# A change to a kernel

A Trainium2 kernel in raw Bass. Each change is traced through the code before it is run; then its result is given, and at the end why.

## The inputs

From the reference program:

~~~python
kernel_name = 'mk_decoder_postln_d1_seqx_r8_0944d7'
~~~

The reference program's inputs, by name, type and shape:

~~~text
x: float32 [4, 256, 256]
ctx_1024: float32 [4, 256, 128]
L0_attn_wq: float32 [256, 256]
L0_attn_bq: float32 [256]
L0_attn_wk: float32 [256, 256]
L0_attn_bk: float32 [256]
L0_attn_wv: float32 [256, 256]
L0_attn_bv: float32 [256]
L0_attn_wg: float32 [256, 256]
L0_attn_bg: float32 [256]
L0_attn_wo: float32 [256, 256]
L0_attn_bo: float32 [256]
L0_attn_gn_w: float32 [256]
L0_attn_gn_b: float32 [256]
L0_attn_gamma: float32 [16]
L0_xattn_in_proj_w: float32 [256, 128]
L0_xattn_conv_w: float32 [256, 4]
L0_xattn_conv_b: float32 [256]
L0_xattn_x_proj_w: float32 [40, 256]
L0_xattn_dt_proj_w: float32 [256, 8]
L0_xattn_dt_proj_b: float32 [256]
L0_xattn_A_log: float32 [256, 16]
L0_xattn_D: float32 [256]
L0_ffn_Wg: float32 [8, 256]
L0_ffn_W1: float32 [896, 256]
L0_ffn_W2: float32 [256, 896]
L0_ffn_W3: float32 [896, 256]
L0_ffn_A1: float32 [8, 32, 256]
L0_ffn_B1: float32 [8, 896, 32]
L0_ffn_A2: float32 [8, 32, 896]
L0_ffn_B2: float32 [8, 256, 32]
L0_ffn_A3: float32 [8, 32, 256]
L0_ffn_B3: float32 [8, 896, 32]
~~~

## The kernel

This version passes the check below. Parts that the changes do not touch are left out, as marked.

~~~python
import concourse.bass as bass
from concourse import mybir
from contextlib import ExitStack
B, S, H = 4, 256, 256
P = 128
NT, NH2 = S // P, H // P
HEADS, DH = 16, 16
GH = P // DH
DI, DS, DR, DC = 256, 16, 8, 4
E, R, F = 8, 32, 896
FM = F // P
EPS = 1e-5
NR = 2 * E + 2
# ... lines 14 to 22 stand in the diff
               ("dtb", 2), ("D", 2), ("alog", 2 * DS)):
    VEC[_n] = (_at, _at + _w)
    _at += _w
NVEC = _at
# ... lines 27 to 33 left out
BLOCK = F // 2
BLOCKS = len(SPLIT) * 2 * F // BLOCK
PER_W = 2 * F // BLOCK
FF_PIECES = [("W1",), ("W3",), ("B3",), ("A1", "A3"), ("A2",), ("W2",), ("B2",)]
PER = dict(
    x_in=16, xn_in=16, ctx_in=16, bc_out=16, b_in0=64, b_in1=64, c_in0=64, c_in1=64, y_out=16,
    conv_in=3, conv_step=6, conv_tanh=1, u_ready=1, dbl_ready=1, dt_parts=4, dt_exp=1, dt_log=1, dt_step=4,
    du_ready=1, decay_ready=2 * DS, drive_ready=UNITS, state_ready=UNITS, out_ready=UNITS,
    y_init=2, y_part=UNITS + 1, zT_ready=1,
    q_ready=2, qm_ready=2, qd_ready=1, k_ready=2, gate_lin=2, gate_tanh=1, gate_ready=1, v_ready=4, kd_ready=1,
    kv_ready=1, sc_ready=8, av_done=4, gn_step=12, gn_pow=1, ro_lin=2, ro_ready=1, xb_ready=1,
# ... lines 45 to 50 left out
)
# ... lines 52 to 58 stand in the diff
G_MEAN, G_VAR, G_OUT, G_Z = range(8, 12)
def order(b):
    return (FIRST, SECOND, LATER, LATER)[b]
# ... lines 62 to 64 left out
SPARES = [("V", 3), ("K", 3), ("G", 3), ("V", 2), ("K", 2), ("G", 2)]
# ... lines 66 to 72 left out
XF_BANK_LAST = [1, 0, 2, 0, 2, 2] + [(1, 0, 3, 4)[m % 4] for m, _ in MAIN]
# ... lines 74 to 84 stand in the diff
DOWNS_LAST = {9: (0,), 10: (1,), 11: (2,)}
# ... lines 86 to 95 left out
def decoder_layer(nc, x, xT, ctxT, vec, rows, gamma, wattn, wssm, wdt, wroute, wff, wsp, out):
# ... lines 97 to 100 left out
    AX = mybir.AxisListType
    with ExitStack() as ctx:
        def sb(name, *shape, dtype=f32):
# ... lines 104 to 110 stand in the diff
        bc_dram = nc.dram_tensor("bc_dram", (B, 2 * DS, S), f32, kind="Internal").ap()
        vec_sb = sb("vec_sb", P, NVEC)
        rows_sb = sb("rows_sb", P, 2, H)
        bv_row, bo_row = (rows_sb[:, i, :] for i in range(2))
        wattn_sb = sb("wattn_sb", P, 5, 2, H)
        wq, wk, wv, wg, wo = (wattn_sb[:, i] for i in range(5))
        wssm_sb = sb("wssm_sb", P, DI + 2 * (DR + 2 * DS))
        w_in = wssm_sb[:, 0:DI]
        w_xp = wssm_sb[:, DI:].rearrange("p (j r) -> p j r", j=2)
        wdt_sb = sb("wdt_sb", DR, DI)
        wroute_sb = sb("wroute_sb", P, 2, E)
# ... lines 122 to 127 left out
        def v_(name):
            a, b_ = VEC[name]
            return vec_sb[:, a:b_]
        wsplit = sb("wsplit", P, 2, len(SPLIT), 2, F, dtype=f32r)
        ident = sb("ident", P, P)
        headblk = sb("headblk", P, P)
        headavg = sb("headavg", P, P)
        bgh = sb("bgh", P, 2)
        cwh = sb("cwh", P, 2, DC)
        cbh = sb("cbh", P, 2)
# ... lines 138 to 144 stand in the diff
        xpad = sb("xpad", P, 2, S + DC - 1)
# ... lines 146 to 156 left out
        decay = sb("decay", P, 2, UN, S)
        bT = sb("bT", P, NT, DS)
        ring = sb("ring", P, RING, UN, S)
        dt_pos = ring[:, 3]
# ... lines 161 to 163 left out
        xT_sb = sb("xT_sb", P, 2, S)
# ... lines 165 to 167 left out
        parity = sb("parity", P, 2)
# ... lines 169 to 174 left out
        vpad = sb("vpad", P, NT, 2, H)
        kv = sb("kv", P, 2, P)
        sc = sb("sc", P, 2, 4, P)
        kd = sc[:, 0, 0:2].rearrange("p a i -> p (a i)")
        gst = sb("gst", P, 2, 6)
        gmv = sb("gmv", P, 2, 2)
        geps = sb("geps", P, 2, 2)
# ... lines 182 to 216 left out
        t1 = sb("t1", P, NT)
# ... lines 218 to 224 stand in the diff
        b3_raw = [ap.rearrange("p k t -> p (k t)") for ap in (keep[:], xsum[:], cv[:], u[:])]
# ... lines 226 to 246 left out
        gen = [ps(f"gen{i}", P, 512) for i in range(2)]
        xf = [ps(f"xf{i}", P, 2, S) for i in range(2)]
        a2p = [ps(f"a2p{i}", P, 2, S) for i in range(2)]
        ret = ps("ret", P, 2, S)
        acc = ps("acc", P, 2, S)
# ... lines 252 to 256 left out
        drives = [xf[0], xf[1], a2p[1]]
        dub = [brow[:, 0], brow[:, 1], crow[:, 0], crow[:, 1]]
# ... lines 259 to 266 stand in the diff
            sem[n] = ctx.enter_context(nc.semaphore(n))
        block = ctx.enter_context(nc.Block())
        def raw_block(w, c):
            return b3_raw[c][:, 0:BLOCK] if w == 3 else raw[w % 2][:, c * BLOCK:(c + 1) * BLOCK]
        def gen_at(b, i):
            return i % 2 if i < g_sc(b) + 8 else 0
# ... lines 273 to 280 left out
        def need(eng, name, b, n):
            value = (GEN_BASE[b] if name == "gen_filled" else b * PER[name]) + n
            if value > 0:
                eng.wait_ge(sem[name], value + (name in GIVEN))
# ... lines 285 to 294 left out
        def of(ap, b):
            return ap[b]
        def v3(ap, n):
            return ap.rearrange("p (t n) -> p t n", n=n)
        def batches(eng, first, stage):
            first(0, 1)
            for b in range(1, B):
                stage(b, b - 1, b + 1 if b + 1 < B else None)
# ... lines 303 to 336 stand in the diff
                            sp.wait_ge(sem["duT_filled"], 1)
                            sp.wait_ge(sem["bT_filled"], 1)
                            need(sp, "y_init", 0, 2)
                            for c in range(PER_W):
                                sp.dma_start(b3_raw[c][:, 0:BLOCK], wsp[3][:, c * BLOCK:(c + 1) * BLOCK]
                                             ).then_inc(sem["w_rawb"], 16)
# ... lines 343 to 346 left out
                        sp.dma_start(wff_sb[:, a:z], wff[:, a:z]).then_inc(sem["w_ff"], 16)
# ... lines 348 to 375 left out
            def spread(b):
                need(sp, "dbl_ready", b, 1)
                sp.dma_start(of(bc_dram, b), dbl[DR:, :]).then_inc(sem["bc_out"], 16)
                need(sp, "bc_out", b, 16)
                for c in range(DS // UN):
# ... lines 381 to 386 left out
                    sp.dma_start(crow[:, c % 2], of(bc_dram, b)[DS + c * UN:DS + (c + 1) * UN].partition_broadcast(P)
                                 ).then_inc(sem[f"c_in{c % 2}"], 16)
# ... lines 389 to 395 stand in the diff
                    spill()
                need(sp, "r1_ready", b - 1, 1)
                sp.dma_start(xn_sb[:], of(x, b)).then_inc(sem["xn_in"], 16)
# ... lines 399 to 401 left out
# ... lines 402 to 408 stand in the diff
# ... lines 409 to 414 left out
# ... lines 415 to 429 stand in the diff
            pool.memset(spread_raw, 0.0).then_inc(pc, 1)
            pool.wait_ge(pc, 8)
            pool.affine_select(out=blk, in_=blk, compare_op=ALU.is_ge, fill=0.0, base=DH - 1,
                               pattern=[[DH, GH], [0, DH]], channel_multiplier=-1).then_inc(pc, 1)
            pool.memset(vpad[:], 0.0).then_inc(pc, 1)
# ... lines 435 to 446 left out
            def drive_unit(b, i):
# ... lines 448 to 454 left out
                pool.tensor_tensor(ring[:, i % RING], du[:, j].unsqueeze(1).broadcast_to([P, UN, S]),
                                   brow[:, c % 2], ALU.mult).then_inc(sem["drive_ready"], 1)
            def times_c(b, i):
# ... lines 458 to 460 left out
# ... lines 461 to 466 stand in the diff
                pool.wait_ge(sem[name], at + c + 1)
                pool.tensor_tensor(wflat[:, 1, w, cs], raw_block(w, c), wflat[:, 0, w, cs], ALU.subtract
                                   ).then_inc(sem["w_low"], 1)
# ... lines 470 to 480 stand in the diff
                need(pool, ready, b, n)
                pool.tensor_tensor(dst[:], src[:], mhalf[:], ALU.pow).then_inc(sem[done], 1)
            def first_times_c(b, i):
# ... lines 484 to 488 left out
                pool.tensor_tensor(unit, unit, first_c[:, c * UN:(c + 1) * UN], ALU.mult).then_inc(sem["out_ready"], 1)
            def gated(b):
                need(pool, "ro_lin", b, 2)
# ... lines 492 to 499 stand in the diff
# ... lines 500 to 513 left out
                    pool.tensor_tensor(du[:], delta[:], u[:], ALU.mult).then_inc(sem["du_ready"], 1)
# ... lines 515 to 555 left out
            pool.wait_ge(pc, CONSTS)
# ... lines 557 to 566 stand in the diff
                    need(act, "dt_step", b, 4)
                to = decay_of(b, i)
                if b == 0 or i not in BANKED:
                    need(act, "state_ready", b, {9: 4, 12: 5, 14: 10}.get(i, max(i - 1, 0)) if b > 0 else max(i - 1, 0))
                elif i == BANKED[0]:
                    need(act, "sc_ready", b, 8)
                else:
                    need(act, "out_ready", b, max(k for k in BANKED if k < i) + 1)
                if b > 0 and i in BANKED:
                    act.activation(to[:, :, 0:1], mhalf[:].unsqueeze(2), ACT.Copy, scale=0.0)
                for n in range(UN):
                    s_ = c * UN + n
                    act.activation(to[:, n, 1:], delta[:, j, 1:], ACT.Exp, scale=nega[:, j, s_:s_ + 1]
                                   ).then_inc(sem["decay_ready"], 1)
            def bank(b, name):
                i = g_sc(b) + G_Z if name == "Z" else order(b).index(name)
                need(act, "gen_filled", b, i + 1)
                return v3(gen[gen_at(b, i)][:], S)
# ... lines 585 to 592 stand in the diff
                need(act, "conv_step", b, 6)
                act.activation(cth, cv[:], ACT.Tanh).then_inc(sem["conv_tanh"], 1)
            def queries(b):
                g = bank(b, "Q")
                need(act, "qd_ready", b, 0)
# ... lines 598 to 604 stand in the diff
                g = bank(b, "DBL")
                need(act, "bc_out", b, 0)
                act.activation(dbl[:], g[0:DR + 2 * DS, 0], ACT.Copy).then_inc(sem["dbl_ready"], 1)
            def positive(b, g):
                for j in range(2):
                    act.activation(dt_pos[:, j], g[:, j], ACT.Relu, bias=v_("dtb")[:, j:j + 1]).then_inc(sem["dt_parts"], 1)
            def softplus(b):
                softplus_exp(b)
                softplus_log(b)
            def softplus_exp(b):
# ... lines 615 to 622 stand in the diff
                need(act, "dt_exp", b, 1)
# ... lines 624 to 630 stand in the diff
                for t in range(2):
                    act.activation(glin[:, t], g[:, t], ACT.Identity, bias=bgh[:, t:t + 1], scale=0.5
                                   ).then_inc(sem["gate_lin"], 1)
# ... lines 634 to 654 left out
            def masked(b, t):
                if b > 0:
                    need(act, "gen_filled", b - 1, g_sc(b - 1) + 8)
                if b == 1 and t == 0:
                    act.wait_ge(sem["k_out"], 32)
                    act.wait_ge(sem["g_out"], 32)
                need(act, "q_ready", b, t + 1)
                for a in range(2):
                    last = act.activation(qm[:, t, a], q_sb[:, t], ACT.Copy, scale=parity[:, a:a + 1])
                last.then_inc(sem["qm_ready"], 1)
            def split_high(w, c):
                if c == 0:
                    if w == 3:
                        act.wait_ge(sem["w_rawb"], 16 * PER_W)
                    else:
                        act.wait_ge(sem["w_raw0"], 32)
                act.activation(wflat[:, 0, w, c * BLOCK:(c + 1) * BLOCK], raw_block(w, c), ACT.Copy
                               ).then_inc(sem["act_high"], 1)
            def fetch(w):
                act.wait_ge(sem["w_low"], PER_W)
                act.dma_start(raw[w % 2], wsp[w]).then_inc(sem[f"w_raw{w % 2}"], 16)
            def rates(b):
                act.wait_ge(sem["bT_filled"], 1)
                act.activation(bT[:], bT_ps[:, 0, 0:NT * DS].rearrange("p (t n) -> p t n", t=NT), ACT.Copy
                               ).then_inc(sem["bT_ready"], 1)
# ... lines 680 to 711 left out
            def z_input(b, r1):
                normed(b, r1, x1, "r1_shift", "x1_ready")
                need(act, "x1_ready", b, 2)
# ... lines 715 to 742 stand in the diff
# ... lines 743 to 760 left out
                act.wait_ge(sem["w_low"], 3 * PER_W)
# ... lines 762 to 802 left out
                act.wait_ge(sem["w_low"], BLOCKS - PER_W + 1)
                act.wait_ge(sem["dve_low"], PER_W - 1)
# ... lines 805 to 863 left out
        def _(pe):
            def mm(o, l, r, **kw):
                return pe.matmul(o, l, r, skip_group_check=True, **kw)
# ... lines 867 to 888 left out
            def gen_bank(b, name, n):
                i = order(b).index(name)
# ... lines 891 to 901 stand in the diff
                    need(pe, "sc_ready", 0, 8)
                    need(pe, "ro_lin", 0, 2 * s)
                elif SPARES[s - 2][0] == "K":
# ... lines 905 to 930 left out
                last.then_inc(sem["gen_filled"], 1)
# ... lines 932 to 936 left out
                last.then_inc(sem["gen_filled"], 1)
            def rates(b):
                need(pe, "u_ready", b, 1)
                for t in range(NT):
                    for j in range(2):
                        last = mm(bT_ps[:, 0, t * DS:(t + 1) * DS], u[:, j, t * P:(t + 1) * P], w_xp[:, j, DR:DR + DS],
                                  start=(j == 0), stop=(j == 1))
                last.then_inc(sem["bT_filled"], 1)
# ... lines 945 to 962 left out
            def step_size(b):
                g = gen_bank(b, "DT", S)
                need(pe, "dbl_ready", b, 1)
                for j in range(2):
# ... lines 967 to 977 stand in the diff
                for t in range(2):
# ... lines 979 to 992 stand in the diff
                              start=(first and t == 0), stop=last)
                return done
            def start_y(b, fb):
# ... lines 996 to 1001 stand in the diff
# ... lines 1002 to 1007 left out
            def base(fb, n):
# ... lines 1009 to 1015 stand in the diff
                    for t in range(2):
                        for i, (wp, xp) in enumerate(PARTS):
# ... lines 1018 to 1029 left out
                        pe.wait_ge(sem["act_high"], 2 * PER_W)
                        pe.wait_ge(sem["w_low"], BLOCKS - PER_W + 1)
                        pe.wait_ge(sem["dve_low"], PER_W - 1)
# ... lines 1033 to 1061 left out
            def scores(b, r):
                t = r // 2
                if r == 0:
                    keys_in(pe, b)
                need(pe, "qm_ready", b, t + 1)
                for k in range(2):
                    gen_free(b, g_sc(b) + 2 * r + k)
                for chunk in range(2):
                    cs = slice(chunk * P, (chunk + 1) * P)
                    for k in range(2):
                        i, w = 2 * r + k, 2 * (r % 2) + k
                        rows = slice(32 * w, 32 * w + 32)
                        done = mm(gen[gen_at(b, g_sc(b) + i)][:, chunk * S:(chunk + 1) * S].rearrange("p (a i) -> p a i", a=2),
                                  kT[rows, t, cs], qm[rows, t, :, cs], start=True, stop=True)
                        if chunk == 1:
                            done.then_inc(sem["gen_filled"], 1)
# ... lines 1078 to 1110 left out
                last.then_inc(sem["gen_filled"], 1)
# ... lines 1112 to 1115 left out
                   ).then_inc(sem["gen_filled"], 1)
# ... lines 1117 to 1119 left out
                mm(gen[gen_at(b, g_sc(b) + G_VAR)][:, 0:2], headavg[:], gsq[:], start=True, stop=True).then_inc(sem["gen_filled"], 1)
            def attention_out(b):
# ... lines 1122 to 1127 left out
                last.then_inc(sem["gen_filled"], 1)
            def expert_inputs(half, w):
                for t in range(2):
                    for k in range(2):
# ... lines 1132 to 1162 stand in the diff
                    else:
                        add_states(b, i - 1)
                    if i == 5:
                        group_mean(b)
# ... lines 1167 to 1172 stand in the diff
                    if i == 14:
# ... lines 1174 to 1192 left out
                pe.wait_ge(sem["w_route"], 16)
# ... lines 1194 to 1219 left out
                pe.wait_ge(sem["w_ff"], 16 * len(FFW))
# ... lines 1221 to 1315 left out
            batches(pe, first, stage)
# ... lines 1317 to 1339 stand in the diff
                    i = order(b).index(i)
                else:
                    i = g_sc(b) + i
# ... lines 1343 to 1356 stand in the diff
                dve.wait_ge(sem["spare_filled"], s + 1)
# ... lines 1358 to 1361 left out
                for t in range(NT):
                    for p_ in range(2):
                        dve.tensor_tensor(pairs(vpad[:, t, p_])[:, :, p_], pairs(spare_ps[s % 2][:, t])[:, :, p_],
                                          pairs(bv_row)[:, :, p_], ALU.add).then_inc(sem["spare_v_ready"], 1)
# ... lines 1366 to 1372 stand in the diff
                        dve.tensor_tensor(pairs(vpad[:, t, p_])[:, :, p_], pairs(g[:, t])[:, :, p_],
                                          pairs(bv_row)[:, :, p_], ALU.add).then_inc(sem["v_ready"], 1)
            def token_keys(b):
                g = bank(b, "KN", H)
# ... lines 1377 to 1385 stand in the diff
                need(dve, "dt_step", b, 1)
                dve.tensor_tensor(dt_w[:], dt_e, dt_w[:], ALU.subtract).then_inc(sem["dt_step"], 1)
            def step_sum(b):
                step_add(b)
                step_last(b)
            def step_add(b):
                need(dve, "dt_step", b, 2)
                need(dve, "dt_log", b, 1)
                dve.tensor_tensor(dt_w[:], dt_w[:], dt_ln[:], ALU.add).then_inc(sem["dt_step"], 1)
            def step_last(b):
                need(dve, "dt_step", b, 3)
# ... lines 1397 to 1404 stand in the diff
                dve.scalar_tensor_tensor(gate[:], gth[:], 1.0, glin_of(b)[:], ALU.add, ALU.mult).then_inc(sem["gate_ready"], 1)
# ... lines 1406 to 1423 left out
            def decayed(b, i):
                need(dve, "gen_filled", b, g_sc(b) + i + 1)
                need(dve, "av_done", b, i // 2)
                dve.tensor_tensor(sc[:, i % 2].rearrange("p (c a) i -> p c a i", c=2),
                                  gen[gen_at(b, g_sc(b) + i)][:].rearrange("p (c a i) -> p c a i", c=2, a=2),
                                  dmask[:, 2 * i:2 * i + 2].unsqueeze(1).broadcast_to([P, 2, 2, P]),
                                  ALU.mult).then_inc(sem["sc_ready"], 1)
# ... lines 1431 to 1464 left out
            def first_scan(b, i):
# ... lines 1466 to 1470 left out
                dve.tensor_tensor_scan(flat(ring[:, i % RING]), flat(decay[:, i % 2]), flat(drives[i % 3][:]), 0.0,
# ... lines 1472 to 1497 stand in the diff
# ... lines 1498 to 1544 left out
                dve.wait_ge(sem["w_low"], BLOCKS - PER_W + 1)
# ... lines 1546 to 1610 left out
            def split_high(w, c):
                if c == 0:
                    dve.wait_ge(sem[f"w_raw{w}"], 16)
                dve.tensor_copy(wflat[:, 0, w, c * BLOCK:(c + 1) * BLOCK], raw_block(w, c)
                                ).then_inc(sem[HIGH_SEM[w][0]], 1)
# ... lines 1616 to 1620 left out
                                  ).then_inc(sem["dve_low"], 1)
# ... lines 1622 to 1740 left out
def kernel(**inputs):
# ... lines 1742 to 1751 left out
    vecs = np.concatenate([cols(g(n)) for n in ("attn_bq", "attn_bk", "attn_bg", "attn_gn_w", "attn_gn_b", "xattn_conv_w",
                                                "xattn_conv_b", "xattn_dt_proj_b", "xattn_D", "xattn_A_log")], axis=1)
    rows = np.stack([g("attn_bv"), g("attn_bo")])
    wattn = np.concatenate([cols(g(n)) for n in ("attn_wq", "attn_wk", "attn_wv", "attn_wg", "attn_wo")], axis=1)
    wssm = np.concatenate([flatT(g("xattn_in_proj_w")), cols(flatT(g("xattn_x_proj_w")))], axis=1)
# ... lines 1757 to 1760 left out
    arrays = {
# ... lines 1762 to 1768 stand in the diff
# ... lines 1769 to 1775 left out
~~~

## The check

Each version is built for the chip and then run in the instruction-level simulator with its race detector on. The run must end, and the outputs must be finite and agree with the reference within bounds. A version can fail by a data race, a semaphore race, a deadlock, NaN or inf, wrong values, a read of memory that it has not written, or a refusal by the build. The simulator fills memory that was never written with NaN and refuses most reads of bytes that still belong to an earlier tile.

## Change 1, to the kernel above

~~~diff
--- before.py
+++ after.py
@@ -14,9 +14,9 @@
 UN = 2
 UNITS = 2 * DS // UN
 RING = 4
-SKEW = 16
-MASKS = 16 * (P // SKEW + 2)
 CONSTS = 18 + E
+EYE, PADDED, BLOCKED = 3, 2, 9
+MASKS = HEADS + 2
 VEC = {}
 _at = 0
 for _n, _w in (("bq", 2), ("bk", 2), ("bg", 2), ("gnw", 2), ("gnb", 2), ("cw", 2 * DC), ("cb", 2),
@@ -52,7 +52,8 @@
 GIVEN = ("xs_used", "xsum_ready", "r3_ready", "a2_ready", "xs_ready", "s_ready", "q3_ready", "y_out")
 READ = dict(IN=("conv_in", 3), Q=("q_ready", 2), K=("k_ready", 2), V=("v_ready", 4), DBL=("dbl_ready", 1),
             KN=("kd_ready", 1), DT=("dt_parts", 4), GATE=("gate_lin", 2), KV=("kv_ready", 1))
-FIRST = ("IN", "Q", "DBL", "DT", "K", "V", "KN", "GATE", "KV")
+FIRST = ("IN", "Q", "DBL", "DT", "KN")
+H_K, H_V, H_G, H_KV = range(1, 5)
 SECOND = ("IN", "Q", "DBL", "DT", "K", "V", "KN", "KV")
 LATER = ("IN", "Q", "DBL", "DT", "KN", "KV")
 GEN_END = [("sc_ready", i + 1) for i in range(8)] + [("gn_step", 6), ("gn_step", 9), ("r1_ready", 1), ("zT_ready", 1)]
@@ -74,11 +75,11 @@
 FILLED_LAST = (0, 1, 4, 5)
 def xf_bank(fb, i):
     return (XF_BANK_LAST if fb == B - 1 else XF_BANK)[i]
-HIGH_DVE = {1: (1, 0), 2: (1, 1), 3: (1, 2), 4: (1, 3)}
+HIGH_DVE = {2: (1, 0), 3: (1, 1), 4: (1, 2), 5: (1, 3)}
 HIGH_ACT = {5: (3, 0), 6: (3, 1), 7: (3, 2), 8: (3, 3), 9: (2, 0), 10: (2, 1), 11: (2, 2), 12: (2, 3)}
-LOW_POOL = {0: (0, 2), 1: (0, 3), 2: (1, 0), 3: (1, 1), 4: (1, 2), 5: (1, 3),
+LOW_POOL = {0: (0, 2), 1: (0, 3), 3: (1, 0), 4: (1, 1), 5: (1, 2), 6: (1, 3),
             8: (3, 0), 9: (3, 1), 10: (3, 2), 11: (3, 3), 12: (2, 0)}
-HIGH_SEM = {0: ("dve_high", 0), 1: ("dve_high", PER_W), 2: ("act_high", PER_W), 3: ("act_high", 0)}
+HIGH_SEM = {0: ("pool_high", 0), 1: ("dve_high", 0), 2: ("act_high", PER_W), 3: ("act_high", 0)}
 SCANS = [[], [0], [1], [2], [3, 4], [5, 6], [7], [8, 9], [10], [11, 12], [13, 14], [15], [], []]
 SUMS = [[], [], [], [0], [1, 2], [3, 4], [5], [6, 7], [8], [9, 10], [11], [12], [13, 14], [15]]
 DOWNS = {9: (0,), 10: (1, 2), 11: (3,), 12: (4,)}
@@ -104,7 +105,6 @@
             return ctx.enter_context(nc.sbuf_tensor(name, list(shape), dtype))
         def ps(name, *shape):
             return ctx.enter_context(nc.psum_tensor(name, list(shape), f32))
-        pow_dram = nc.dram_tensor("pow_dram", (HEADS, SKEW, 2 * P), f32, kind="Internal").ap()
         k_dram = nc.dram_tensor("k_dram", (2, P, 2, S), f32, kind="Internal").ap()
         g_dram = nc.dram_tensor("g_dram", (2, P, 2, S), f32, kind="Internal").ap()
         v_dram = nc.dram_tensor("v_dram", (2, P, NT, 2, H), f32, kind="Internal").ap()
@@ -138,7 +138,8 @@
         nega = sb("nega", P, 2, DS)
         slots8 = sb("slots8", P, E)
         mhalf = sb("mhalf", P, 2)
-        gamma_sb = sb("gamma_sb", HEADS, 1)
+        gamma_b = sb("gamma_b", P, HEADS)
+        gamma_c = sb("gamma_c", P, 2)
         dmask = sb("dmask", P, HEADS, P)
         qdec = sb("qdec", P, 2, P)
         ctx_sb = sb("ctx_sb", P, S)
@@ -218,7 +219,6 @@
         t2 = sb("t2", P, NT)
         top = sb("top", P, NT, 2)
         keep = sb("keep", P, NT, H)
-        powrow = keep[0:HEADS, 0]
         xsum = sb("xsum", P, 2, S)
         work = sb("work", P, 14 * S)
         raw = [work[:, i * 2 * F:(i + 1) * 2 * F] for i in range(2)]
@@ -259,8 +259,8 @@
         first_c = am[:].bitcast(f32).rearrange("p a k n t -> p (a k n) t")
         wflat = wsplit[:].rearrange("p q w t f -> p q w (t f)")
         sem = {n: ctx.enter_context(nc.semaphore(n)) for n in PER}
-        for n in ("w_vec", "w_rows", "w_gamma", "w_attn", "w_ssm", "w_dt", "w_route", "w_ff", "pow_out", "mask_in",
-                  "pool_const", "dve_const", "act_const", "pow_step", "spread_const", "w_raw0", "w_raw1", "w_rawb", "act_high", "dve_high", "w_low", "dve_low", "c_first0", "c_first1",
+        for n in ("w_vec", "w_rows", "w_gamma", "w_decay", "w_q", "w_k", "w_v", "w_g", "w_o", "w_ssm", "w_dt", "w_route", "w_ff", "eye_filled", "mask_ready", "head_filled", "pool_high",
+                  "pool_const", "dve_const", "act_const", "spread_const", "w_raw0", "w_raw1", "w_rawb", "act_high", "dve_high", "w_low", "dve_low", "c_first0", "c_first1",
                   "bT_filled", "bT_ready", "duT_filled", "dub_ready",
                   "gen_filled", "g1_filled", "x_spare2", "x_spare3", "spare_filled", "spare_k_ready", "spare_g_ready",
                   "spare_v_ready", "k_out", "g_out", "v_out", "k_back", "g_back", "v_back"):
@@ -303,34 +303,34 @@
             stage(None, B - 1, None)
         @block.sync
         def _(sp):
+            def attention_weight(i, name):
+                sp.dma_start(wattn_sb[:, i], wattn[:, i * 2 * H:(i + 1) * 2 * H].rearrange("p (k n) -> p k n", k=2)
+                             ).then_inc(sem[name], 16)
+            sp.dma_start(vec_sb[:], vec).then_inc(sem["w_vec"], 16)
+            sp.dma_start(wssm_sb[:], wssm).then_inc(sem["w_ssm"], 16)
+            attention_weight(0, "w_q")
+            sp.dma_start(xT_sb[:], xT[0]).then_inc(sem["x_in"], 16)
+            attention_weight(1, "w_k")
+            attention_weight(2, "w_v")
+            sp.dma_start(wdt_sb[:], wdt).then_inc(sem["w_dt"], 16)
             for name in GIVEN:
                 sp.sem_inc(sem[name], 1)
-            sp.dma_start(vec_sb[:], vec).then_inc(sem["w_vec"], 16)
-            sp.dma_start(ctx_sb[:], ctxT[0]).then_inc(sem["ctx_in"], 16)
-            sp.dma_start(wssm_sb[:], wssm).then_inc(sem["w_ssm"], 16)
-            sp.dma_start(gamma_sb[:], gamma).then_inc(sem["w_gamma"], 16)
-            sp.dma_start(wdt_sb[:], wdt).then_inc(sem["w_dt"], 16)
-            sp.dma_start(xT_sb[:], xT[0]).then_inc(sem["x_in"], 16)
-            sp.dma_start(wattn_sb[:], wattn).then_inc(sem["w_attn"], 16)
             sp.dma_start(rows_sb[:], rows.partition_broadcast(P)).then_inc(sem["w_rows"], 16)
+            attention_weight(3, "w_g")
             sp.dma_start(xn_sb[:], x[0]).then_inc(sem["xn_in"], 16)
-            sp.wait_ge(sem["pow_step"], 9)
-            sp.dma_start(pow_dram, powrow.unsqueeze(1).broadcast_to([HEADS, SKEW, 2 * P])).then_inc(sem["pow_out"], 16)
-            def masks():
-                sp.wait_ge(sem["pow_out"], 16)
-                for k in range(0, P, SKEW):
-                    sp.dma_start(dmask[k:k + SKEW],
-                                 bass.AP(tensor=pow_dram.tensor, offset=P - 1 - k,
-                                         ap=[[2 * P - 1, SKEW], [2 * P * SKEW, HEADS], [1, P]])).then_inc(sem["mask_in"], 16)
-                for t in range(2):
-                    sp.dma_start(qdec[:, t], bass.AP(tensor=pow_dram.tensor, offset=t * GH * 2 * P * SKEW + P,
-                                                     ap=[[2 * P * SKEW, GH], [2 * P, DH], [1, P]])).then_inc(sem["mask_in"], 16)
-                sp.dma_start(wroute_sb[:], wroute).then_inc(sem["w_route"], 16)
+            attention_weight(4, "w_o")
+            sp.dma_start(wroute_sb[:], wroute).then_inc(sem["w_route"], 16)
+            def first_rows():
+                need(sp, "bc_out", 0, 16)
+                for k, (s0, s1) in enumerate(((0, 2 * UN), (2 * UN, DS))):
+                    sp.dma_start(first_c[:, s0:s1], of(bc_dram, 0)[DS + s0:DS + s1].partition_broadcast(P)
+                                 ).then_inc(sem[f"c_first{k}"], 16)
             def feed_forward_weights(piece):
                 for name in FF_PIECES[piece]:
                     if name in SPLIT:
                         i = SPLIT.index(name)
                         if i == 1:
+                            first_rows()
                             sp.wait_ge(sem["spread_const"], 1)
                         if i == 3:
                             sp.wait_ge(sem["c_first0"], 16)
@@ -389,7 +389,10 @@
             def reload(b):
                 need(sp, "gen_filled", b - 1, order(b - 1).index("IN") + 1)
                 sp.dma_start(ctx_sb[:], of(ctxT, b)).then_inc(sem["ctx_in"], 16)
-                need(sp, "gen_filled", b - 1, order(b - 1).index(("GATE", "V", "Q")[b - 1]) + 1)
+                if b == 1:
+                    sp.wait_ge(sem["head_filled"], H_G)
+                else:
+                    need(sp, "gen_filled", b - 1, order(b - 1).index((None, "V", "Q")[b - 1]) + 1)
                 sp.dma_start(xT_sb[:], of(xT, b)).then_inc(sem["x_in"], 16)
                 if b == 1:
                     spare_inputs()
@@ -402,7 +405,6 @@
             def store(fb):
                 need(sp, "y_ready", fb, 2)
                 sp.dma_start(of(out, fb), yo[:]).then_inc(sem["y_out"], 16)
-            masks()
             for piece in range(len(FF_PIECES)):
                 feed_forward_weights(piece)
             reload(1)
@@ -415,15 +417,15 @@
         @block.gpsimd
         def _(pool):
             pc = sem["pool_const"]
-            pool.memset(powrow, 0.0).then_inc(sem["pow_step"], 1)
+            pool.memset(ident[:], 0.0).then_inc(pc, 1)
             pool.memset(xpad[:], 0.0).then_inc(pc, 1)
-            pool.memset(ident[:], 0.0).then_inc(pc, 1)
+            pool.wait_ge(pc, 1)
+            pool.affine_select(out=ident[:], in_=ident[:], compare_op=ALU.not_equal, fill=1.0, base=0,
+                               pattern=[[-1, P]], channel_multiplier=1).then_inc(pc, 1)
             pool.memset(headblk[:], 1.0).then_inc(pc, 1)
             pool.memset(mhalf[:], -0.5).then_inc(pc, 1)
             pool.memset(decay[:], 0.0).then_inc(pc, 1)
-            pool.wait_ge(pc, 5)
-            pool.affine_select(out=ident[:], in_=ident[:], compare_op=ALU.not_equal, fill=1.0, base=0,
-                               pattern=[[-1, P]], channel_multiplier=1).then_inc(pc, 1)
+            pool.wait_ge(pc, 4)
             blk = headblk[:].rearrange("p (g r) -> p g r", r=DH)
             pool.affine_select(out=blk, in_=blk, compare_op=ALU.is_ge, fill=0.0, base=0,
                                pattern=[[-DH, GH], [0, DH]], channel_multiplier=1).then_inc(pc, 1)
@@ -461,6 +463,10 @@
                 need(pool, "out_ready", b, i)
                 unit = ring[:, i % RING]
                 pool.tensor_tensor(unit, unit, crow[:, c % 2], ALU.mult).then_inc(sem["out_ready"], 1)
+            def split_high(c):
+                if c == 0:
+                    pool.wait_ge(sem["w_raw0"], 16)
+                pool.tensor_copy(wflat[:, 0, 0, c * BLOCK:(c + 1) * BLOCK], raw_block(0, c)).then_inc(sem["pool_high"], 1)
             def split_low(w, c):
                 cs = slice(c * BLOCK, (c + 1) * BLOCK)
                 name, at = HIGH_SEM[w]
@@ -470,11 +476,12 @@
             def decayed_queries(b):
                 need(pool, "q_ready", b, 2)
                 if b == 0:
-                    pool.wait_ge(sem["mask_in"], MASKS)
-                    pool.wait_ge(sem["w_rows"], 16)
+                    pool.wait_ge(sem["mask_ready"], MASKS)
                 pool.tensor_tensor(qd[:], q_sb[:, :, P:], qdec[:], ALU.mult).then_inc(sem["qd_ready"], 1)
             def bias(b):
                 need(pool, "xn_in", b, 16)
+                if b == 0:
+                    pool.wait_ge(sem["w_rows"], 16)
                 pool.tensor_tensor(xb[:], xn_sb[:], bo_row.unsqueeze(1).broadcast_to([P, NT, H]), ALU.add
                                    ).then_inc(sem["xb_ready"], 1)
             def root(b, src, dst, ready, n, done):
@@ -492,8 +499,14 @@
                 need(pool, "gate_ready", b, 1)
                 pool.tensor_tensor(ro[:], rlin[:], gate[:], ALU.mult).then_inc(sem["ro_ready"], 1)
             def first(b, nb):
+                need(pool, "u_ready", b, 1)
+                bias(b)
+                split_high(0)
+                split_high(1)
                 decayed_queries(b)
-                bias(b)
+                need(pool, "du_ready", b, 1)
+                split_high(2)
+                split_high(3)
                 split_low(0, 0)
                 split_low(0, 1)
                 for i in range(UNITS):
@@ -557,10 +570,15 @@
             batches(pool, first, stage)
         @block.scalar
         def _(act):
+            act.dma_start(gamma_b[:], gamma.partition_broadcast(P)).then_inc(sem["w_gamma"], 16)
+            act.dma_start(ctx_sb[:], ctxT[0]).then_inc(sem["ctx_in"], 16)
+            for t in range(2):
+                act.dma_start(gamma_c[:, t:t + 1], bass.AP(tensor=gamma.tensor, offset=t * GH, ap=[[1, GH], [0, DH], [1, 1]])
+                              ).then_inc(sem["w_decay"], 16)
             act.wait_ge(sem["w_vec"], 16)
             act.activation(nega[:], v_("alog").rearrange("p (j n) -> p j n", j=2), ACT.Exp).then_inc(sem["act_const"], 1)
             act.wait_ge(sem["dve_const"], 3)
-            act.wait_ge(sem["pool_const"], 1)
+            act.wait_ge(sem["pool_const"], PADDED)
             def decays(b, i):
                 j, c = i % 2, i // 2
                 if i == 0:
@@ -585,8 +603,9 @@
             def conv_input(b):
                 g = bank(b, "IN")
                 need(act, "drive_ready", b, 0)
-                act.activation(xpad[:, :, DC - 1:], g, ACT.Copy).then_inc(sem["conv_in"], 1)
                 for j in range(2):
+                    if j == 1:
+                        act.activation(xpad[:, :, DC - 1:], g, ACT.Copy).then_inc(sem["conv_in"], 1)
                     act.activation(cv[:, j], g[:, j], ACT.Identity, bias=cbh[:, j:j + 1],
                                    scale=cwh[:, j, DC - 1:DC]).then_inc(sem["conv_in"], 1)
             def conv_tanh(b):
@@ -598,7 +617,11 @@
                 for t in range(2):
                     act.activation(q_sb[:, t], g[:, t], ACT.Identity, bias=v_("bq")[:, t:t + 1]).then_inc(sem["q_ready"], 1)
             def keys(b):
-                g = bank(b, "K")
+                if b == 0:
+                    act.wait_ge(sem["head_filled"], H_K)
+                    g = xf[1]
+                else:
+                    g = bank(b, "K")
                 for t in range(2):
                     act.activation(kT[:, t], g[:, t], ACT.Identity, bias=v_("bk")[:, t:t + 1]).then_inc(sem["k_ready"], 1)
             def low_rank(b):
@@ -615,8 +638,6 @@
                 g = bank(b, "DT")
                 for j in range(2):
                     act.activation(dt_abs[:, j], g[:, j], ACT.Abs, bias=v_("dtb")[:, j:j + 1]).then_inc(sem["dt_parts"], 1)
-                if b == 0:
-                    positive(b, g)
                 need(act, "dt_parts", b, 2)
                 act.activation(dt_e, dt_abs[:], ACT.Exp, scale=-1.0).then_inc(sem["dt_exp"], 1)
             def softplus_log(b):
@@ -624,7 +645,8 @@
                 act.activation(dt_ln[:], dt_e, ACT.Ln, bias=1.0).then_inc(sem["dt_log"], 1)
             def gate_linear(b):
                 if b == 0:
-                    g = bank(b, "GATE")
+                    act.wait_ge(sem["head_filled"], H_G)
+                    g = acc
                 else:
                     g = ret
                     act.wait_ge(sem["g1_filled"], 1)
@@ -715,28 +737,24 @@
                 act.activation(zth[:], x1[:], ACT.Tanh, scale=0.5).then_inc(sem["z_tanh"], 1)
             def first(b, nb):
                 conv_input(b)
+                queries(b)
+                act.wait_ge(sem["dve_const"], 5)
+                masked(b, 0)
                 conv_tanh(b)
-                queries(b)
+                masked(b, 1)
+                keys(b)
                 low_rank(b)
                 need(act, "dbl_ready", b, 1)
                 act.dma_start(of(bc_dram, b), dbl[DR:, :]).then_inc(sem["bc_out"], 16)
+                softplus(b)
                 rates(b)
-                softplus(b)
-                keys(b)
                 act.wait_ge(sem["pool_const"], CONSTS)
                 act.activation(spreadw[:].rearrange("q i p -> q (i p)"), spread_raw, ACT.Copy).then_inc(sem["spread_const"], 1)
                 act.activation(le[:, 0, 0:2], mhalf[:], ACT.Exp).then_inc(sem["act_const"], 1)
-                need(act, "bc_out", b, 16)
-                for k, (s0, s1) in enumerate(((0, 2 * UN), (2 * UN, DS))):
-                    act.dma_start(first_c[:, s0:s1], of(bc_dram, b)[DS + s0:DS + s1].partition_broadcast(P)
-                                  ).then_inc(sem[f"c_first{k}"], 16)
-                act.wait_ge(sem["dve_const"], 5)
+                decays(b, 0)
                 drive_columns(b, 0)
-                decays(b, 0)
+                decays(b, 1)
                 gate_linear(b)
-                masked(b, 0)
-                decays(b, 1)
-                masked(b, 1)
                 drive_columns(b, 1)
                 decays(b, 2)
                 start_y(b)
@@ -891,11 +909,12 @@
                 gen_free(b, i)
                 return v3(gen[gen_at(b, i)][:], n)
             def project(b, name, w):
-                g = gen_bank(b, name, S)
+                project_to(gen_bank(b, name, S), w).then_inc(sem["gen_filled"], 1)
+            def project_to(g, w):
                 for t in range(2):
                     for k in range(2):
                         last = mm(g[:, t], w[:, k, t * P:(t + 1) * P], xT_sb[:, k], start=(k == 0), stop=(k == 1))
-                last.then_inc(sem["gen_filled"], 1)
+                return last
             def spare(s):
                 kind, b = SPARES[s]
                 if s < 2:
@@ -967,11 +986,12 @@
                     last = mm(g[:, j], wdt_sb[:, j * P:(j + 1) * P], dbl[0:DR, :], start=True, stop=True)
                 last.then_inc(sem["gen_filled"], 1)
             def token_values(b):
-                g = gen_bank(b, "V", H)
+                values_to(gen_bank(b, "V", H)).then_inc(sem["gen_filled"], 1)
+            def values_to(g):
                 for t in range(NT):
                     for k in range(2):
                         last = mm(g[:, t], xT_sb[:, k, t * P:(t + 1) * P], wv[:, k], start=(k == 0), stop=(k == 1))
-                last.then_inc(sem["gen_filled"], 1)
+                return last
             def token_keys(b):
                 g = gen_bank(b, "KN", H)
                 keys_in(pe, b)
@@ -979,14 +999,18 @@
                     last = pe.transpose(g[:, 0, t * P:(t + 1) * P], kT[:, t, 0:P], ident[:])
                 last.then_inc(sem["gen_filled"], 1)
             def chunk_state(b):
-                g = gen_bank(b, "KV", P)
+                if b == 0:
+                    need(pe, "k_ready", b, 2)
+                    g, filled = xf[1], "head_filled"
+                else:
+                    g, filled = gen_bank(b, "KV", P), "gen_filled"
                 need(pe, "kd_ready", b, 1)
                 values_in(pe, b)
                 for t in range(2):
                     for p_ in range(2):
-                        last = mm(g[:, t], kd[:, t * P:(t + 1) * P], vpad[:, 0, p_, t * P:(t + 1) * P],
+                        last = mm(g[:, t, 0:P], kd[:, t * P:(t + 1) * P], vpad[:, 0, p_, t * P:(t + 1) * P],
                                   start=(p_ == 0), stop=(p_ == 1))
-                last.then_inc(sem["gen_filled"], 1)
+                last.then_inc(sem[filled], 1)
             def flip_add(cols, src, first, last):
                 for t in range(NT):
                     done = mm(acc[:, t, cols], src[:, t * P:(t + 1) * P], ident[:], is_transpose=True,
@@ -996,6 +1020,8 @@
                 need(pe, "y_init", b, 2)
                 if fb is not None:
                     need(pe, "aml_ready", fb, 4)
+                else:
+                    need(pe, "gate_lin", b, 2)
                 for j in range(2):
                     last = flip_add(slice(j * P, (j + 1) * P), yT[:, j], j == 0, False)
                 last.then_inc(sem["y_part"], 1)
@@ -1009,7 +1035,8 @@
                 m, k = MAIN[n]
                 xf_free(fb, X_MAIN + n)
                 if n == 0:
-                    pe.wait_ge(sem["dve_high"], 2 * PER_W)
+                    pe.wait_ge(sem["pool_high"], PER_W)
+                    pe.wait_ge(sem["dve_high"], PER_W)
                     pe.wait_ge(sem["w_low"], 2 * PER_W)
                     need(pe, "xl_ready", fb, 1)
                 for half in range(2):
@@ -1132,31 +1159,38 @@
                         last = mm(a2p[half][:, t], w[:, k, t * P:(t + 1) * P], x2T[:, k], start=(k == 0), stop=(k == 1))
                 last.then_inc(sem["a_filled"], 1)
             def first(b, nb):
+                pe.wait_ge(sem["pool_const"], EYE)
+                pe.transpose(xf[0][:, 0, 0:P], ident[:], ident[:]).then_inc(sem["eye_filled"], 1)
                 pe.wait_ge(sem["w_ssm"], 16)
                 context(b)
-                pe.wait_ge(sem["w_attn"], 16)
+                pe.wait_ge(sem["w_q"], 16)
                 need(pe, "x_in", b, 16)
                 project(b, "Q", wq)
+                pe.wait_ge(sem["w_k"], 16)
+                project_to(xf[1], wk).then_inc(sem["head_filled"], 1)
+                pe.wait_ge(sem["w_v"], 16)
+                values_to(ret).then_inc(sem["head_filled"], 1)
                 low_rank(b)
-                rates(b)
                 pe.wait_ge(sem["w_dt"], 16)
                 step_size(b)
-                project(b, "K", wk)
-                token_values(b)
-                pe.wait_ge(sem["pool_const"], CONSTS)
+                rates(b)
                 token_keys(b)
-                project(b, "GATE", wg)
+                scores(b, 0)
+                pe.wait_ge(sem["w_g"], 16)
+                project_to(acc, wg).then_inc(sem["head_filled"], 1)
+                chunk_state(b)
                 flip_inputs(b)
+                pe.wait_ge(sem["mask_ready"], MASKS)
                 drive(b, 0)
+                need(pe, "kv_ready", b, 1)
                 drive(b, 1)
-                chunk_state(b)
                 for i in range(UNITS):
                     if i > 0 and i + 2 < UNITS:
                         drive(b, i + 2)
-                    if 1 <= i <= 4:
-                        values(b, i - 1)
                     if i < 4:
-                        scores(b, i)
+                        values(b, i)
+                    if i < 3:
+                        scores(b, i + 1)
                     if i == 0:
                         drive(b, 2)
                         start_y(b, None)
@@ -1167,6 +1201,7 @@
                     if i == 6:
                         group_var(b)
                     if i == 9:
+                        pe.wait_ge(sem["w_o"], 16)
                         attention_out(b)
                     if i in SPARE_STEP:
                         spare(SPARE_STEP[i])
@@ -1317,23 +1352,28 @@
         @block.vector
         def _(dve):
             dc = sem["dve_const"]
-            dve.wait_ge(sem["w_gamma"], 16)
-            dve.wait_ge(sem["pow_step"], 1)
-            one = P - 1
-            dve.memset(powrow[:, one:one + 1], 1.0)
-            dve.tensor_copy(powrow[:, one + 1:one + 2], gamma_sb[:]).then_inc(sem["pow_step"], 1)
-            known = 1
-            while known < P:
-                dve.wait_ge(sem["pow_step"], 2 + known.bit_length() - 1)
-                dve.tensor_scalar(powrow[:, one + 1 + known:one + 1 + 2 * known], powrow[:, one + 1:one + 1 + known],
-                                  powrow[:, one + known:one + known + 1], None, ALU.mult).then_inc(sem["pow_step"], 1)
-                known *= 2
             dve.wait_ge(sem["w_vec"], 16)
             dve.tensor_scalar(bgh[:], v_("bg"), 0.5, None, ALU.mult).then_inc(dc, 1)
             dve.tensor_scalar(cwh[:].rearrange("p j k -> p (j k)"), v_("cw"), 0.5, None, ALU.mult).then_inc(dc, 1)
             dve.tensor_scalar(cbh[:], v_("cb"), 0.5, None, ALU.mult).then_inc(dc, 1)
+            def masks(h0, h1):
+                for h in range(h0, h1):
+                    dve.tensor_tensor_scan(dmask[:, h], gamma_b[:, h:h + 1].broadcast_to([P, P]), xf[0][:, 0, 0:P], 0.0,
+                                           ALU.mult, ALU.add).then_inc(sem["mask_ready"], 1)
+            def query_decays():
+                dve.wait_ge(sem["w_decay"], 32)
+                for t in range(2):
+                    dve.tensor_tensor_scan(qdec[:, t], gamma_c[:, t:t + 1].broadcast_to([P, P]), geps[:, 0, 0:1].broadcast_to([P, P]), 1.0,
+                                           ALU.mult, ALU.add).then_inc(sem["mask_ready"], 1)
+            dve.wait_ge(sem["w_gamma"], 16)
+            dve.wait_ge(sem["eye_filled"], 1)
+            masks(0, 6)
             dve.wait_ge(sem["act_const"], 1)
             dve.tensor_scalar(nega[:], nega[:], -1.0, None, ALU.mult).then_inc(dc, 1)
+            dve.wait_ge(sem["pool_const"], BLOCKED)
+            dve.tensor_reduce(parity[:], headblk[:].rearrange("p (w a d) -> p a d w", a=2, d=DH)[:, :, 0], AX.X, ALU.add
+                              ).then_inc(dc, 1)
+            masks(6, 8)
             dve.wait_ge(dc, 4)
             def bank(b, i, n):
                 if isinstance(i, str):
@@ -1343,14 +1383,17 @@
                 need(dve, "gen_filled", b, i + 1)
                 return v3(gen[gen_at(b, i)][:], n)
             def conv(b):
-                need(dve, "conv_in", b, 3)
                 for k in range(DC - 1):
                     for j in range(2):
                         i = 2 * k + j
+                        if k == 0:
+                            need(dve, "conv_in", b, 2 + j)
                         if i >= 2:
                             need(dve, "conv_step", b, i - 1)
                         dve.scalar_tensor_tensor(cv[:, j], xpad[:, j, k:k + S], cwh[:, j, k:k + 1], cv[:, j],
                                                  ALU.mult, ALU.add).then_inc(sem["conv_step"], 1)
+                if b == 0:
+                    masks(8, 10)
                 need(dve, "conv_tanh", b, 1)
                 dve.scalar_tensor_tensor(u[:], cth, 1.0, cv[:], ALU.add, ALU.mult).then_inc(sem["u_ready"], 1)
             def spare_values(s):
@@ -1366,7 +1409,11 @@
             def token_values(b):
                 if b == 1:
                     dve.wait_ge(sem["v_out"], 32)
-                g = bank(b, "V", H)
+                if b == 0:
+                    dve.wait_ge(sem["head_filled"], H_V)
+                    g = ret
+                else:
+                    g = bank(b, "V", H)
                 pairs = lambda ap: ap.rearrange("p (w a d) -> p w a d", a=2, d=DH)
                 for t in range(NT):
                     for p_ in range(2):
@@ -1377,9 +1424,13 @@
                 heads = lambda ap: ap.rearrange("p (h d) -> p h d", d=DH)
                 dve.tensor_tensor(heads(kd), heads(g[:, 0]), dmask[:, :, P - 1:P].broadcast_to([P, HEADS, DH]), ALU.mult
                                   ).then_inc(sem["kd_ready"], 1)
-            def step_size(b):
-                step_small(b)
-                step_sum(b)
+            def positive(b):
+                need(dve, "gen_filled", b, order(b).index("DT") + 1)
+                need(dve, "dt_parts", b, 2)
+                g = v3(gen[gen_at(b, order(b).index("DT"))][:], S)
+                for j in range(2):
+                    dve.tensor_scalar(dt_pos[:, j], g[:, j], v_("dtb")[:, j:j + 1], 0.0, ALU.add, ALU.max
+                                      ).then_inc(sem["dt_parts"], 1)
             def step_small(b):
                 need(dve, "dt_exp", b, 1)
                 dve.tensor_scalar(dt_w[:], dt_e, 1.0, -1.0, ALU.add, ALU.add).then_inc(sem["dt_step"], 1)
@@ -1397,8 +1448,12 @@
                 need(dve, "dt_parts", b, 4)
                 dve.tensor_tensor(delta[:], dt_w[:], dt_pos[:], ALU.add).then_inc(sem["dt_step"], 1)
             def chunk_state(b):
-                g = bank(b, "KV", P)
-                dve.tensor_tensor(kv[:], g[:, 0:2], headblk[:].unsqueeze(1).broadcast_to([P, 2, P]), ALU.mult
+                if b == 0:
+                    dve.wait_ge(sem["head_filled"], H_KV)
+                    g = xf[1][:, :, 0:P]
+                else:
+                    g = bank(b, "KV", P)[:, 0:2]
+                dve.tensor_tensor(kv[:], g, headblk[:].unsqueeze(1).broadcast_to([P, 2, P]), ALU.mult
                                   ).then_inc(sem["kv_ready"], 1)
             def gate_silu(b):
                 need(dve, "gate_tanh", b, 1)
@@ -1472,26 +1527,26 @@
                                        ALU.mult, ALU.add).then_inc(sem["state_ready"], 1)
             def first(b, nb):
                 conv(b)
+                masks(10, HEADS)
+                dve.wait_ge(sem["mask_ready"], HEADS)
+                token_keys(b)
+                positive(b)
                 step_small(b)
                 dve.wait_ge(sem["w_rows"], 16)
                 dve.wait_ge(sem["pool_const"], CONSTS)
-                dve.tensor_reduce(parity[:], headblk[:].rearrange("p (w a d) -> p a d w", a=2, d=DH)[:, :, 0], AX.X, ALU.add
-                                  ).then_inc(dc, 1)
                 token_values(b)
                 step_sum(b)
                 need(dve, "dt_step", b, 4)
                 dve.tensor_tensor(du[:], delta[:], u[:], ALU.mult).then_inc(sem["du_ready"], 1)
-                dve.wait_ge(sem["mask_in"], MASKS)
-                token_keys(b)
-                for c in range(PER_W):
-                    split_high(0, c)
+                query_decays()
+                chunk_state(b)
+                decayed(b, 0)
+                decayed(b, 1)
                 for i in range(UNITS):
                     first_scan(b, i)
-                    if i == 0:
-                        chunk_state(b)
-                    if 1 <= i <= 4:
-                        decayed(b, 2 * i - 2)
-                        decayed(b, 2 * i - 1)
+                    if i < 3:
+                        decayed(b, 2 * i + 2)
+                        decayed(b, 2 * i + 3)
                     if i == 5:
                         group_stats(b)
                     if i == 6:
@@ -1762,7 +1817,7 @@
         "x": x.reshape(B, NT, P, H).transpose(0, 2, 1, 3),
         "xT": x.transpose(0, 2, 1).reshape(B, 2, P, S).transpose(0, 2, 1, 3),
         "ctxT": a["ctx_1024"].transpose(0, 2, 1),
-        "vec": vecs, "rows": rows, "gamma": g("attn_gamma").reshape(HEADS, 1), "wattn": wattn, "wssm": wssm,
+        "vec": vecs, "rows": rows, "gamma": g("attn_gamma").reshape(HEADS), "wattn": wattn, "wssm": wssm,
         "wdt": flatT(g("xattn_dt_proj_w")), "wroute": cols(flatT(g("ffn_Wg"))), "wff": wff,
         "wsp": np.stack([cols(m) for m in (flatT(g("ffn_W1")), flatT(g("ffn_W3")), lora(g("ffn_B1")), lora(g("ffn_B3")))]),
     }
~~~

### Trace

1. Diff, in order.
   - Constants: `SKEW` goes; `EYE, PADDED, BLOCKED = 3, 2, 9`; `MASKS = 18`.
   - `FIRST` shrinks from 9 to 5 fills; `H_K..H_KV` = 1..4.
   - `HIGH_DVE`, `LOW_POOL` and `HIGH_SEM` shift.
   - `pow_dram`, `gamma_sb` and `powrow` go; `gamma_b` and `gamma_c` come. Semaphores change.
   - SP: split attention weights, `first_rows`, reload wait.
   - Pool: reordered constants, `split_high`, new `first`.
   - ACT: DMAs at the top, conv order, K from `xf[1]`, gate from `acc`.
   - PE: eye in `xf[0]`, K and KV in `xf[1]`, V in `ret`, gate in `acc`.
   - DVE: scans build the masks; it also takes `positive`.
   - Host: `gamma` becomes 1-D.

2. Pool counts. The order is ident 1, xpad 2, `wait 1`, select 3, headblk 4, mhalf 5, decay 6, `wait 4`, blk 7, spread_raw 8, `wait 8`, second blk 9. That matches EYE=3, PADDED=2 and BLOCKED=9. Increments come from one FIFO engine, so `wait 1` means ident and `wait 4` means headblk. `CONSTS` keeps its total because one ident, one xpad and one select remain.

3. Mask values. Partition k of the eye holds 1 at column k. The scan gives state = gamma*state + eye: 0 before k, 1 at k, gamma^(i-k) after. The old table read offset `P-1-k+i`, the same power. `kd` reads column 127, gamma^(127-k), unchanged. For `qdec` the start is 1.0, so column 0 is gamma and column i is gamma^(i+1); the old offset `P` also gave gamma^1. `gamma_c` repeats heads t*8..t*8+7 sixteen times each, 128 values. `w_decay` reaches 32 after two DMAs, and the wait is 32.

4. Does `geps[:, 0, 0:1]` hold zero? Its writer is in left-out lines. DVE has passed `wait_ge(pool_const, CONSTS)` before `query_decays`. The shape matches `gmv` (mean, var), which suggests [0, EPS], but the printed lines do not prove it. No fault can be rested on this.

5. Scan operands: `gamma_b` in SBUF and `xf[0]` in PSUM, one PSUM tensor input, which the Trainium skill's VectorE limit in "PSUM — Partial Sum Buffer" allows. The output is fp32 SBUF.

6. Life of the eye in `xf[0]`. PE writes it after pool_const 3; DVE waits `eye_filled`. The next printed writer is `drive(b, 0)`, behind `mask_ready >= 18`, after all 16 head scans. That wait closes the reuse. No ACT read of this bank is printed before it.

7. `xf[1]`. K is projected (head_filled 1), ACT `keys` reads and raises k_ready to 2, PE `chunk_state` waits k_ready 2 before writing and raises head_filled to 4, DVE reads and raises kv_ready, and PE waits kv_ready 1 before `drive(b, 1)`. Each handover is ordered. head_filled order on PE is K 1, V 2, G 3, KV 4.

8. `ret` and `acc`. V goes to `ret`; PE `chunk_state` calls `values_in`, and `values(b,0)` comes later. The gate goes to `acc`; `start_y` now waits gate_lin 2 before flipping into `acc`. Could `bT_ps` or the du transpose share `ret` or `acc`? The binding lines are left out. ACT `rates` also moved behind `softplus`, so du_ready no longer implies that `bT_ps` was read. The du transpose target and its waits are unprinted, so no collision can be shown.

9. `gen` banks. Fills are IN 0, Q 1, DBL 0, DT 1, KN 0, scores 5..12 starting at bank 1. The old start 9 was odd too, so parity holds. Score fill 5 follows DT, whose reader count is dt_parts 4; fill 6 follows KN, kd_ready 1. `positive` waits dt_parts 2, so DVE reads DT only after ACT's two reads, and its own increments make 4. ACT's wait for 2 can be met only by its own, since DVE is gated on them.

10. conv_in is now cv0 = 1, xpad = 2, cv1 = 3. DVE waits 2 for j=0 and 3 for j=1. The k=0 step needs xpad and cv[j]; both are covered.

11. `kd` aliases `sc[:, 0, 0:2]`. `decayed(b, 0)` overwrites it, but DVE `chunk_state` comes first and waits head_filled 4, which PE raises after reading kd. Closed. `decayed(2)` needs av_done 1, from `values(0)`.

12. Deadlock trace of `first`.
   - PE does eye, IN, Q, K, V, DBL, DT, rates, KN, scores 0, gate, KV, flips, mask wait, drives.
   - DVE does masks, conv, masks, keys, positive, step, values, du, query_decays, chunk_state, decayed 0 and 1, scan 0.
   - Scores 0 needs qm (ACT, early), dt_parts 4 and kd_ready, none of which waits on scores.
   - Trip 0: `values(0)` needs sc_ready 2, already given before scan 0; `scores(1)` reuses banks freed by sc_ready 1 and 2. Trip 2: `values(2)`, `scores(3)`. Trip 3: `values(3)` only. DVE's last `decayed(7)` is at i=2, matching.
   - No cycle appears.

13. ACT reads parity in `masked` behind dve_const 5. DVE's order is bgh, cwh, cbh, nega, parity = 5; parity waits pool_const 9. ACT's first wait, 3, needs nothing ACT has yet to do. No loop.

14. The removed PE `wait CONSTS`: headavg and vpad are still covered, through v_ready and the last two increments of mask_ready, whose DVE producers follow DVE's own CONSTS wait. `ident` is covered by EYE.

15. Weight splits. Pool copies w=0 after w_raw0 16 and raises pool_high to 4; its low part waits c+1 on the same queue. `fetch` waits w_low 4, after all raw[0] reads. DVE w=1 runs at i=2..5 and Pool's low part at 3..6, so the wait is satisfiable. PE waits pool_high 4 and dve_high 4, the new totals.

16. SP. `first_rows` waits bc_out 16, which ACT raises after DBL; the weights needed for that (ssm, q, k, v) are issued earlier, and w_dt, w_g and w_o too. `first_c` now may land during `softplus`; whether a dt scratch buffer overlaps `am` is unprinted. Reload 1 waits head_filled 3, after Q, K, V and gate have read xT. Slices of 512 columns reshape to [P, 2, 256].

17. Weighing. Every printed handover closes. The riskiest new access is DVE's long read of the eye in `xf[0]`, closed by PE's `wait_ge(sem["mask_ready"], MASKS)` before `drive(b, 0)`. Residual risk lies in the unprinted bindings of `bT_ps` and the softplus scratch, and in the unprinted writer of `geps`. The forecast is a pass.

Verdict before the run: it passes the check (chance of passing: 75 in 100).

### Result

The version passed the check.

## Why change 1 passed

A near version failed with a data race:

~~~text
PsumBankConflict: PSUM bank conflict (core 0): DVE READ(gen1) and the earlier Activation READ(gen1) both use PSUM bank 1, partitions 0-31, and nothing orders them: the earlier instruction is Activation instruction #21 and engine DVE is only synchronized with Activation instructions through #18.
Prior Instruction I-859 : ACT Activation out=[dt.float32@yT_set+256:[[512, 128], [1, 256]]] in=[dt.float32@gen1_set+256:[[512, 128], [1, 256]], dt.float32@vec_sb_set+21:[[56, 128], [1, 1]], 1, 0] func=ActivationFunctionType.Abs  update:S[dt_parts]++1
[cut]
~~~

From that version to this one:

~~~diff
--- before.py
+++ after.py
@@ -1364,5 +1364,5 @@
                 dve.wait_ge(sem["w_decay"], 32)
                 for t in range(2):
-                    dve.tensor_tensor_scan(qdec[:, t], gamma_c[:, t:t + 1].broadcast_to([P, P]), decay[:, 0, 0, 0:P], 1.0,
+                    dve.tensor_tensor_scan(qdec[:, t], gamma_c[:, t:t + 1].broadcast_to([P, P]), geps[:, 0, 0:1].broadcast_to([P, P]), 1.0,
                                            ALU.mult, ALU.add).then_inc(sem["mask_ready"], 1)
             dve.wait_ge(sem["w_gamma"], 16)
@@ -1427,4 +1427,5 @@
             def positive(b):
                 need(dve, "gen_filled", b, order(b).index("DT") + 1)
+                need(dve, "dt_parts", b, 2)
                 g = v3(gen[gen_at(b, order(b).index("DT"))][:], S)
                 for j in range(2):
~~~

The easiest place to break is the new `positive(b)` on DVE, which takes over the Relu work that ACT did for batch 0. Both engines now read the DT fill. In `FIRST`, DT has index 3, so `gen_at` gives 3 % 2 = 1, which is `gen1`. `gen_filled` orders DVE only after PE's write. ACT's two `ACT.Abs` reads of the same bank wait for the same fill, so that wait leaves the two readers unordered.

The passing version adds `need(dve, "dt_parts", b, 2)`. For batch 0 the first two increments of `dt_parts` can only come from ACT's two Abs instructions, because DVE's own two come after this wait. A value of 2 therefore means that both reads have ended.

The near version lacked that line. The diff's other changed line, the zero operand of the scan in `query_decays`, reads only SBUF (`decay` before, `geps` after) and so cannot be this PSUM fault. The message names a DVE read of `gen1` against ACT's Abs on `gen1_set+256`, instruction #21, which updates `dt_parts`, with DVE synchronized only through #18. The offset 256 is the second Abs, j = 1. The DVE instruction's text is cut, but it is likely the one in `positive`.

The deciding rule is in the message and in the Trainium skill's "PSUM — Partial Sum Buffer": two engines may not use one bank and quadrant at once, reads against reads included. The checker's pass does not settle the chip.

The trace in hindsight. The forecast was right. Step 9 decided it: it names the `dt_parts` wait of 2 and shows that only ACT's increments can meet it. It argues by order and counts, without saying that read against read is itself a conflict. Step 17 ranks the eye in `xf[0]` as the riskiest new access, while the near run broke on `gen1`.

Steps 4, 8 and 16 left doubts on left-out lines: the contents of `geps`, the binding of `bT_ps`, and a possible overlap of `am` with a softplus scratch. The pass settles that none of them fails this check; it does not show which unseen line closes each.

To carry over. When part of the work on one PSUM bank moves from one engine to another, check that the two readers are ordered with each other as well as after the writer, and that only the other reader's increments can meet the wait.
